# A change to a kernel

A Trainium2 kernel in raw Bass. Each change is traced through the code before it is run; then its result is given, and at the end why.

## The inputs

From the reference program:

~~~python
kernel_name = 'mk_gps_d1_gnn_r8_1d8c5e'
~~~

The reference program's inputs, by name, type and shape:

~~~text
x: float32 [2500, 1024]
src: int32 [42500]
dst: int32 [42500]
edge_weight: float32 [42500]
L0_gnn_W: float32 [1024, 1024]
L0_mix_Wq: float32 [1024, 1024]
L0_mix_bq: float32 [1024]
L0_mix_Wk: float32 [1024, 1024]
L0_mix_bk: float32 [1024]
L0_mix_Wv: float32 [1024, 1024]
L0_mix_bv: float32 [1024]
L0_mix_weights: float32 [16, 64, 64]
L0_ffn_w_gate: float32 [512, 1024]
L0_ffn_w_up: float32 [512, 1024]
L0_ffn_w_down: float32 [1024, 512]
~~~

## The kernel

This version passes the check below. Parts that the changes do not touch are left out, as marked.

~~~python
import numpy as np
import concourse.bass as bass
from concourse import mybir
F32 = mybir.dt.float32
F32R = mybir.dt.float32r
BF16 = mybir.dt.bfloat16
I32 = mybir.dt.int32
U32 = mybir.dt.uint32
ALU = mybir.AluOpType
ACT = mybir.ActivationFunctionType
AX = mybir.AxisListType
P = 128
NODES = 2500
EDGES = 42500
D = 1024
KT = D // P
# ... lines 17 to 19 left out
ROWS = 125
TILES = NODES // ROWS
GT = 4
GN = GT * ROWS
GROUPS = TILES // GT
LN_EPS = 1e-5
QUANT_EPS = 1e-5
ROUND = 1.5 * 2.0 ** 23
A_PITCH = 2560
CH_BLOCK = 8
PAIRS = CH_BLOCK // 2
FULL = EDGES // P
TAIL = EDGES - FULL * P
BLOCKS = (EDGES + P * CH_BLOCK - 1) // (P * CH_BLOCK)
CHUNKS = BLOCKS * CH_BLOCK
ROWS_C = CHUNKS
CT = ROWS_C // 4
KEYS_TILE = 14
WARM = 10
ALONE = 20
COLS = FULL + 1
NP = TILES // 2
HALF = TILES // 2
EXT = D + 2
HALF_ROW = D // 2
PITCH = P + 2
SLOTS = KT + 2
WIDE = SLOTS * PITCH
AGAIN = (3, 4)
WITH_SUM = (5, 8)
G_LEFT = [(0, "567"), (0, "0134"), (1, "1234"), (1, "567")]
G_RIGHT = [(2, "0246"), (2, "357"), (3, "345"), (4, "456"), (5, "567"), (6, "678"), (7, "789")]
LEFT_WIDTHS = tuple(4 * P if len(w) == 4 else 3 * PITCH for _, w in G_LEFT)
RIGHT_WIDTHS = tuple(4 * P if len(w) == 4 else 3 * PITCH for _, w in G_RIGHT)
LEFT_SCALES = [[(0, 390, 2.0)], [(0, 128, 1.0), (128, 512, 2.0)], [(0, 128, 1.0), (128, 512, 2.0)], [(0, 390, 2.0)]]
# ... lines 55 to 61 stand in the diff
GEV = [sum(len(s) for s in (LEFT_SCALES + RIGHT_SCALES)[:n + 1]) for n in range(NB)]
G_ITEMS = 2 * TILES
ITEMS = G_ITEMS + 4 * KT
EDGE_PLAN = [1] * TILES + [0, 0, 0, 0, 1, 1, 1, 1] + [0, 1, 1, 1, 1, 1, 0, 1] + [1] * KT \
    + [1, 1, 1, 1, 1, 1, 0, 0] + [4] + [2] * KT + [3, 3] + [3, 2] * (KT // 2) + [3, 3] + [4] * 18 + [0] * 2
STEP_Q, STEP_K, STEP_FOLD = TILES, TILES + 2 * KT, TILES + 4 * KT
STEP_T, STEP_W = STEP_FOLD + 1, STEP_FOLD + 1 + TILES
assert sum(EDGE_PLAN) == BLOCKS * PAIRS
SBUF_AT = 16640
SMALL_AT = SBUF_AT
KEYS_AT = SMALL_AT + 4096
W_AT = KEYS_AT + 5 * 4 * ROWS_C
S_AT = W_AT + 2 * 4 * KT * EXT
E_AT = S_AT + 2 * 4 * KT * WIDE
END_AT = 229368
CHUNK_OF = {(0, h): h - 1 for h in range(1, HALF)} | {(1, 1): 9, (1, 2): 10, (1, 9): 11}
STATS_PAIR, QUANT_PAIR = 3, 5
FULL_BLOCKS, LAST_ROWS = GN // 32, GN % 32
assert sorted(CHUNK_OF.values()) == list(range(12))
WEIGHTS_AT = (HALF + 2, HALF + 5, 2 * HALF + 3)
def split_rows(eng, dst, src, sem):
    cut = 112
    eng.dma_start(dst[0:cut], src[0:cut]).then_inc(sem, 16)
    eng.dma_start(dst[cut:ROWS], src[cut:ROWS]).then_inc(sem, 16)
def layer_kernel(nc, x, src, dst, edge_weight, W, Wq, bq, Wk, bk, Wv, bv, mix_w, w_gate, w_up, w_down, out):
    A = [nc.dram_tensor(f"A_dense{m}", (A_PITCH, A_PITCH), F32).ap() for m in range(2)]
    key_d = nc.dram_tensor("key_rows", (ROWS_C, P), F32).ap()
    ew_d = nc.dram_tensor("weight_rows", (ROWS_C, P), F32).ap()
    xnT_d = nc.dram_tensor("xnT", (TILES, P, KT, ROWS), F32).ap()
    wvT_d = nc.dram_tensor("wvT", (KT, P, D), F32).ap()
    z_d = nc.dram_tensor("z", (NODES, D), F32).ap()
    wT_d = nc.dram_tensor("ternary", (12, P, D), BF16).ap()
    cursor = {}
    def zone(label, at, end):
        cursor[label] = at
        def put(name, shape, dt=F32):
            size = 2 if dt == BF16 else 4
            here = cursor[label]
            cursor[label] = here + (int(np.prod(shape[1:])) * size + 31) // 32 * 32
            assert cursor[label] <= end, (name, cursor[label], end)
            return nc.alloc_sbuf_tensor_at(name, shape, dt, offset=here)
        return put
    small = zone("small", SMALL_AT, KEYS_AT)
    ident = small("ident", [P, P])
    ident16 = small("ident16", [P, P], BF16)
    earlier = small("earlier", [P, 2, P])
    eps = small("eps", [P, 1])
    neg_round = small("neg_round", [P, 1])
    bias = small("bias", [P, 2, KT, 2])
    squares = small("squares", [P, 2, KT])
    parts = small("parts", [P, 2, NB + 1])
# ... lines 113 to 118 stand in the diff
    wabs = small("wabs", [P, 12])
    wsum = small("wsum", [P, 3])
    wq_sc = small("wq_sc", [P, 3, 4])
    f_sc = small("f_sc", [P, GT])
    x_back = small("x_back", [P, TILES])
    g_back = small("g_back", [P, TILES])
    u_back = small("u_back", [P, TILES])
    h_sc = small("h_sc", [P, 3, 4])
    keys = zone("keys", KEYS_AT, W_AT)
    key = keys("key", [P, ROWS_C])
    ew = keys("ew", [P, ROWS_C])
    away = keys("away", [P, ROWS_C])
    wtot = keys("wtot", [P, ROWS_C])
    dup = keys("dup", [P, ROWS_C])
    cell = zone("cells", KEYS_AT + 2 * 4 * ROWS_C, W_AT)("cell", [P, ROWS_C], U32)
    late_keys = zone("late_keys", KEYS_AT + 4 * ROWS_C, W_AT)
    s_all = late_keys("s_all", [P, TILES, HEADS])
    Aside = zone("late_pair", KEYS_AT + 2 * 4 * ROWS_C, W_AT)("Aside", [P, 2, GN])
    assert cursor["late_keys"] <= KEYS_AT + 2 * 4 * ROWS_C
    wz = zone("W", W_AT, S_AT)
    WH = wz("WH", [P, KT, D], F32R)
    WL = wz("WL", [P, KT, D], F32R)
    raw = zone("W1", W_AT, S_AT)("raw", [P, 2 * KT, EXT])
    w1 = zone("W1r", W_AT + 4 * 4 * EXT, S_AT)
    XT = w1("XT", [P, GT, KT, ROWS])
    ring = zone("W1n", W_AT + 8 * 4 * EXT, S_AT)("ring", [P, 3, 2, WIDE], F32R)
    brow = zone("W1b", W_AT + 60 * D, S_AT)("brow", [P, D])
    X = zone("S1", S_AT, E_AT)("X", [P, TILES, D])
    split = zone("S2", S_AT, E_AT)("split", [P, KT, 2, WIDE], F32R)
    th = zone("S2t", S_AT, E_AT)
    TH = th("TH", [P, KT, D], F32R)
    TL = th("TL", [P, KT, D], F32R)
    bb = th("bb", [P, D])
    stage = th("stage", [P, 2, D])
    turned = th("turned", [P, D])
    S = zone("S3", S_AT, E_AT)("S", [P, TILES, D])
    e1 = zone("E1", E_AT, END_AT)
    keyrow = e1("keyrow", [P, 2, CH_BLOCK * P])
    ewrow = e1("ewrow", [P, 2, CH_BLOCK * P])
    junk = e1("junk", [P, 2, 7, P], BF16)
    at = cursor["E1"]
    e1g = zone("E1g", at, END_AT)
    Gs = e1g("Gs", [P, NB, 512])
    bd = e1g("bd", [P, KT, P])
    bdq = e1g("bdq", [P, KT, P])
    zeros = e1g("zeros", [P, A_PITCH // 5])
    e1k = zone("E1k", at, at + 4 * NB * 512)
    kT_sb = e1k("kT_sb", [P, 8, P])
# ... lines 167 to 181 stand in the diff
    fqb = e2b("fqb", [P, 2, D], BF16)
    bvb = zone("E2c", E_AT + 16 * D, late)("bvb", [P, D])
    rs_all = zone("S3r", S_AT + 4 * TILES * D, E_AT)("rs_all", [P, TILES, HEADS])
    row7 = zone("E2v", E_AT + 16 * D, END_AT)("row7", [P, D])
    w3 = zone("W3", W_AT, S_AT)
    wT = w3("wT", [P, 3, 4, D], BF16)
    SH = w3("SH", [P, 2, D], F32R)
    SL = w3("SL", [P, 2, D], F32R)
    zr = w3("zr", [P, GT, D])
    rc = w3("rc", [P, 2, D])
    e3 = zone("E3", E_AT, END_AT)
    Araw = e3("Araw", [P, 2, GN])
    AH = [e3(f"AH{i}", [P, GN], F32R) for i in range(2)]
    AL = [e3(f"AL{i}", [P, GN], F32R) for i in range(2)]
    SL1 = zone("E3s", cursor["E3"], E_AT + 16 * D)("SL1_first", [P, D], F32R)
    first_S = ((SH0, SL0), (SH1, SL1))
    e3w = zone("E3w", cursor["E3"] + 4 * 2 * D, cursor["E3"] + 12 * 2 * D)
    turned_at = cursor["E3"] + 12 * 2 * D
    sums_in = zone("E3t", turned_at, turned_at + 16 * D)("sums_in", [P, 16, D // 4])
    gwb = e3w("gwb", [P, 2, D])
    gqb = e3w("gqb", [P, 2, D], BF16)
    gTb = e3w("gTb", [P, 2, D], BF16)
    rq16 = e3("rq16", [P, TILES, D], BF16)
    s6 = zone("S6", S_AT, E_AT)
    rt = s6("rt", [P, 2, D])
    rqT = s6("rqT", [P, 2, KT, P], BF16)
    gate = s6("gate", [P, 2, INNER])
    hid = s6("hid", [P, 2, INNER])
    hq16 = s6("hq16", [P, 2, INNER], BF16)
# ... lines 211 to 213 left out
    def sums_of(g):
        return last_sums if isinstance(g, int) and g == GROUPS - 1 else sums_in
# ... lines 216 to 240 left out
    s_Azero = sems("s_Azero", 2)
# ... lines 242 to 250 left out
    s_f6 = sem("s_f6")
    s_fT = sems("s_fT", 2)
    s_fabs = sem("s_fabs")
    s_fb = sem("s_fb")
# ... lines 255 to 275 left out
    s_norm = sem("s_norm")
# ... lines 277 to 289 left out
    s_rstd = sem("s_rstd")
# ... lines 291 to 295 left out
    s_std = sem("s_std")
# ... lines 297 to 301 left out
    s_x = sems("s_x", NP)
    s_second = sem("s_second")
    s_xev = sems("s_xev", 2)
    s_xn = sem("s_xn")
# ... lines 306 to 328 left out
    s_bdq = sem("s_bdq")
# ... lines 330 to 340 left out
    def edge_pair(dve, pair, uses, block_slot, i):
# ... lines 342 to 344 left out
        for c in range(2):
            col = bass.ds(pair * 2 + c, 1)
            nc.vector.scalar_tensor_tensor(junk[:, slot, 2 * c:2 * c + 2, :].rearrange("p a n -> p (a n)"), row,
                                           key[:, col], wrow, ALU.is_equal, ALU.mult, accum_out=wtot[:, col])
        nc.vector.scalar_tensor_tensor(junk[:, slot, 4, :], row[:, 0:P], key[:, bass.ds(pair * 2, 1)],
                                       earlier[:, 1, :], ALU.is_equal, ALU.mult,
                                       accum_out=dup[:, bass.ds(pair * 2, 1)])
        nc.vector.scalar_tensor_tensor(junk[:, slot, 5:7, :].rearrange("p a n -> p (a n)"), row,
                                       key[:, bass.ds(pair * 2 + 1, 1)],
                                       earlier[:, :, :].rearrange("p a n -> p (a n)"), ALU.is_equal, ALU.mult,
                                       accum_out=dup[:, bass.ds(pair * 2 + 1, 1)]).then_inc(s_pair[slot], 1)
    def edge_flags(dve, b):
# ... lines 357 to 359 left out
        nc.vector.scalar_tensor_tensor(dup[:, cols], dup[:, cols], 1.0, away[:, cols], ALU.min, ALU.mult).then_inc(s_flags, 1)
# ... lines 361 to 391 left out
    v_rows = [zx[:, 0, :], zx[:, 1, :], keyrow[:, 0, :], keyrow[:, 1, :], ewrow[:, 0, :], ewrow[:, 1, :], row7[:, :],
              zx[:, 0, :]]
# ... lines 394 to 399 left out
    def bank_ready(eng, pos):
        if pos >= 8 + NB:
            eng.wait_ge(s_bs, pos - 8 - NB + 1)
        elif pos >= 8:
            eng.wait_ge(s_gev, GEV[pos - 8])
    def bank_done(eng, n, b):
        if b == (NR if n % 2 else NL) - 1:
            eng.wait_ge(s_gm, (TILES, G_ITEMS, G_ITEMS + KT, G_ITEMS + 2 * KT, G_ITEMS + 3 * KT, ITEMS)[n])
        else:
            eng.wait_ge(s_bank, n // 2 * (NB - 2) + (NL - 1 if n % 2 else 0) + b + 1)
# ... lines 410 to 416 left out
    def _(sp):
        def load_pair(p):
            split_rows(sp, X[:, 2 * p:2 * p + 2, :],
                       x[2 * p * ROWS:(2 * p + 2) * ROWS, :].rearrange("(t r) d -> r t d", r=ROWS), s_x[p])
        for t in range(2):
            split_rows(sp, X[:, t, :], x[t * ROWS:(t + 1) * ROWS, :], (s_x[0], s_second)[t])
# ... lines 423 to 437 left out
        for p in range(3, NP):
# ... lines 439 to 449 left out
        for i in range(GT):
            sp.wait_ge(s_xTout[i], 16 * GROUPS)
# ... lines 452 to 473 left out
        sp.wait_ge(s_bs, 2 * NB)
# ... lines 475 to 501 left out
        for t in range(TILES):
            next_tile(TILES + t)
            next_key_rows(STEP_W + t, STEP_W + t + 1)
            if t == 17:
                for i in range(2):
                    sp.wait_ge(s_Azero[i], 16 * A_PITCH // P)
# ... lines 508 to 518 left out
        def load_x(t, i):
            split_rows(sp, zx[:, i, :], x[bass.ds(t * ROWS, ROWS), :], s_zx[i])
# ... lines 521 to 530 left out
        def stage4_tile(h, i):
# ... lines 532 to 540 left out
            split_rows(sp, z_d[bass.ds(t * ROWS, ROWS), :], zx[:, i, :], s_xout[i])
# ... lines 542 to 562 left out
        with sp.Fori(WEIGHTS_AT[-1] + 1, GROUPS * HALF - 1) as hh:
            load_next_A(hh)
        for i in range(2):
            sp.wait_ge(s_hi5[i], GROUPS * HALF)
            sp.wait_ge(s_lo5[i], GROUPS * HALF)
            sp.wait_ge(s_pe5[i], GROUPS * HALF)
        sp.wait_ge(s_added, 192 * (GROUPS - 1))
# ... lines 570 to 582 left out
        for c in range(2):
            cols = slice(c * 512, (c + 1) * 512)
# ... lines 585 to 591 left out
    def _(pool):
# ... lines 593 to 606 left out
        STRIPS = A_PITCH // P
        def zero_strip(m, r):
            i = m * STRIPS + r
            if i >= 2:
                pool.wait_ge(s_Azero[i % 2], 16 * (i // 2))
            pool.dma_start(A[m][r * P:(r + 1) * P, :].rearrange("p (r c) -> p r c", r=5),
                           zeros[:, None, :].to_broadcast([P, 5, A_PITCH // 5])).then_inc(s_Azero[i % 2], 16)
# ... lines 614 to 628 left out
        pool.wait_ge(s_xn, 1)
        zero_strip(0, 0)
        pool.wait_ge(s_xn, 2)
        for t in (key, away):
            pool.iota(t[:, :], [[0, ROWS_C // 2], [1, 2]], base=A_PITCH - 2, channel_multiplier=A_PITCH,
# ... lines 634 to 637 left out
        for i in range(2):
            pool.wait_ge(s_Azero[i], 16 * (STRIPS // 2))
# ... lines 640 to 642 left out
        for i in range(2):
            pool.wait_ge(s_Azero[i], 16 * STRIPS)
# ... lines 645 to 665 left out
        def add_sums(g, n, blocks):
            first, last = n * 8, min(n * 8 + 8, FULL_BLOCKS)
            for a in blocks:
                cols = slice(a * 256, (a + 1) * 256)
# ... lines 670 to 687 left out
            pool.wait_ge(s_pe5[0], m + 1)
            add_sums(g, 0, (2, 3))
            pool.wait_ge(s_pe5[1], m + 1)
            pool.wait_ge(s_added, done + 64)
            rows_back(g, 0)
            add_sums(g, 1, (0, 1))
            pool.wait_ge(s_pe5[0], m + 3)
            add_sums(g, 1, (2, 3))
            pool.wait_ge(s_added, done + 192)
            rows_back(g, 1)
        for c in range(9):
            move_chunk(c)
        residual_rows(0)
        for c in range(9, 12):
            move_chunk(c)
        for g in range(1, GROUPS - 1):
            residual_rows(g)
        done = 192 * (GROUPS - 1)
        for d in range(GT):
            pool.wait_ge(s_r[d], GROUPS)
        add_sums(GROUPS - 1, 0, range(4))
        pool.wait_ge(s_added, done + 64)
        rows_back(GROUPS - 1, 0)
        add_sums(GROUPS - 1, 1, range(4))
        pool.wait_ge(s_added, done + 192)
        rows_back(GROUPS - 1, 1)
    @block.scalar
    def _(act):
        def deviations(a, b):
# ... lines 717 to 722 stand in the diff
                act.wait_ge(s_gm, n - 2)
            high, rows = by_slot(ring[0:ROWS, n % 3, 0, :]), by_block(X[0:ROWS, n % TILES, :])
            last = nc.scalar.activation(high[:, 0:KT, 0:P], rows, ACT.Copy)
            if n >= TILES:
                last = nc.scalar.activation(high[:, KT:SLOTS, 0:P], rows[:, AGAIN[0]:AGAIN[1] + 1, :], ACT.Copy)
            last.then_inc(s_hi, 1)
        def transposed_rows(n):
            act.wait_ge(s_xtr[n % 2], n // 2 + 1)
            if n >= GT:
                act.wait_ge(s_xTout[n % GT], n // GT * 16)
            nc.scalar.activation(XT[:, n % GT], by_block(two_banks(2 + n % 2))[:, :, 0:ROWS], ACT.Copy).then_inc(s_xev[n % 2], 1)
        def write_transposed(n):
            act.wait_ge(s_xev[n % 2], n // 2 + 1)
            act.dma_start(xnT_d[n].rearrange("p k r -> p (k r)"), XT[:, n % GT].rearrange("p k r -> p (k r)")).then_inc(s_xTout[n % GT], 16)
        def evacuate_gram(right, b):
            bank_done(act, right, b)
            for lo, hi, scale in (RIGHT_SCALES if right else LEFT_SCALES)[b]:
                pos = b + right * NL
                nc.scalar.activation(Gs[:, pos, lo:hi], PS[:, pos % 8, lo:hi], ACT.Copy, scale=scale).then_inc(s_gev, 1)
        act.wait_ge(s_const, 4)
        nc.scalar.activation(norms[:, 7, 0:1], eps[:, :], ACT.Sqrt)
        deviations(0, 1)
        high_of_rows(0)
        deviations(1, 2)
        for n in range(TILES):
            high_of_rows(n + 1)
# ... lines 749 to 754 stand in the diff
                act.wait_ge(s_tr0, 1)
                nc.scalar.activation(bd[:, :, :], by_block(two_banks(3)), ACT.Copy).then_inc(s_ev0, 1)
            if n == KEYS_TILE:
                for q in range(2):
                    act.wait_ge(s_tr0, q + 2)
                    nc.scalar.activation(kT_sb[0:CT, 4 * q:4 * q + 4, :], PS[0:CT, 4 + q, :].rearrange("p (b n) -> p b n", b=4),
                                         ACT.Copy).then_inc(s_ev0, 1)
                act.wait_ge(s_ev0, 3)
                for q, dram in ((0, key_d), (1, ew_d)):
                    act.dma_start(dram.rearrange("(b c) p -> c b p", c=CT), kT_sb[0:CT, 4 * q:4 * q + 4, :]).then_inc(s_kout, 16)
            if n == KEYS_TILE + 1:
                act.wait_ge(s_tr0, 4)
                act.wait_ge(s_pad, 4)
                nc.scalar.activation(bias[:, :, :, 0], PS[:, 6, 0:2 * KT].rearrange("p (m j) -> p m j", m=2),
                                     ACT.Copy).then_inc(s_ev0, 1)
        write_transposed(TILES - 1)
        high_of_rows(TILES + 1)
        act.wait_ge(s_kout, 32)
        for b in range(NL):
            evacuate_gram(0, b)
        for n in range(TILES + 2, G_ITEMS):
            high_of_rows(n)
        def high_of_weights(m, j):
            n = m * KT + j
            act.wait_ge(s_raw[0 if n < 4 else 1 if n < KT else 2], 32 + 16 * (4 if n < KT else KT))
            if m:
                act.wait_ge(s_gm, G_ITEMS + KT + j + 1)
            high, rows = by_slot(split[:, j, 0, :]), by_block(raw[:, n, 0:D])
            nc.scalar.activation(high[:, 0:KT, 0:P], rows, ACT.Copy)
            nc.scalar.activation(sum_columns(split[:, j, 0, :]), bias[:, m, j, 0:1].to_broadcast([P, 2]), ACT.Copy)
# ... lines 785 to 813 left out
        nc.scalar.activation(norms[:, 4, :], norms[:, 3, :], ACT.Exp, scale=-0.5).then_inc(s_norm, 1)
        act.wait_ge(s_bb, 1)
        nc.scalar.activation(bb[:, :], two_banks(3), ACT.Copy).then_inc(s_bb, 1)
        for t in range(TILES):
# ... lines 818 to 823 left out
            nc.scalar.activation(ex[0:ROWS, i, :], ex[0:ROWS, i, :], ACT.Exp).then_inc(s_ex[i], 1)
# ... lines 825 to 892 left out
        def deviation(g):
            act.wait_ge(s_rmv, g + 1)
            nc.scalar.activation(std[0:ROWS, 0:GT], group_mv[0:ROWS, :, 1], ACT.Sqrt, bias=eps[0:ROWS, :]).then_inc(s_std, 1)
        def integers(g, d):
            act.wait_ge(s_rq[d % 2], g * (GT // 2) + d // 2 + 1)
            nc.scalar.activation(rq16[0:ROWS, bass.ds(g * GT + d, 1), :].rearrange("p o n -> p (o n)"),
                                 rc[0:ROWS, d % 2, :], ACT.Identity, bias=neg_round[0:ROWS, :]).then_inc(s_rq16[d % 2], 1)
# ... lines 900 to 903 left out
        def high_beside_chunk(g, h):
# ... lines 905 to 909 left out
            if (g, h) in CHUNK_OF:
# ... lines 911 to 914 left out
                nc.scalar.activation(gqb[:, c % 2, :], gwb[:, c % 2, :], ACT.Identity, bias=neg_round[:, :]).then_inc(s_fq16[c % 2], 1)
# ... lines 916 to 934 left out
        with act.Fori(2, GROUPS) as g:
# ... lines 936 to 940 left out
        def silu_gate(t, i, m):
            act.wait_ge(s_acc[2 * i], GROUPS + m + 1)
            act.wait_ge(s_h[i], m)
            nc.scalar.activation(gate[0:ROWS, i, :], PS[0:ROWS, 2 * i, :], ACT.Silu,
                                 scale=g_back[0:ROWS, bass.ds(t, 1)]).then_inc(s_gate[i], 1)
        def ffn_tile(h, i):
            act.wait_ge(s_hq[i], h + 1)
            act.wait_ge(s_xtr[i], HALF + h)
            nc.scalar.activation(hq16[0:ROWS, i, :], hid[0:ROWS, i, :], ACT.Identity,
                                 bias=neg_round[0:ROWS, :]).then_inc(s_hq16[i], 1)
# ... lines 951 to 962 left out
        act.wait_ge(s_fb, 1)
        silu_gate(0, 0, 0)
        for t in range(TILES):
            if t == TILES - GT - 1:
                act.wait_ge(s_fb, 2)
            ffn_tile(t // 2, t % 2)
            if t == TILES - 4:
                transposed_x(1, HALF - 1)
            if t == STATS_AT[1]:
                deviation(GROUPS - 1)
            if t in ROUNDED_AT:
                integers(GROUPS - 1, ROUNDED_AT.index(t))
    @block.vector
    def _(dve):
        def pads(buf, n):
            return buf.bitcast(F32).rearrange("p a h (s n) -> p (a h) s n", n=PITCH)[:, :, :, P:PITCH]
        nc.vector.memset(pads(ring[:, :, :, :], 3), 0.0).then_inc(s_pad, 1)
        dve.wait_ge(s_pad, 1)
        for r in range(3):
            one = nc.vector.memset(sum_columns(ring[:, r, 0, :].bitcast(F32)), 1.0)
        one.then_inc(s_pad, 2)
        nc.vector.memset(bias[:, :, :, 1], 0.0).then_inc(s_pad, 1)
        def row_sums(a, b):
            dve.wait_ge((s_x[0], s_second)[a] if a < 2 else s_x[a // 2], 32)
            if a >= 4:
                dve.wait_ge(s_st, a - 2)
            for t in range(a, b):
                for c in range(2):
                    nc.vector.bn_stats(stats[0:ROWS, t % GT, c, :], X[0:ROWS, t, c * 512:(c + 1) * 512]).then_inc(s_stc, 1)
            dve.wait_ge(s_stc, 2 * b)
            for t in range(a, b):
# ... lines 994 to 1006 stand in the diff
            rows = by_block(X[0:ROWS, n % TILES, :])
            last = nc.vector.tensor_tensor(low[:, 0:KT, 0:P], rows, high[:, 0:KT, 0:P].bitcast(F32), ALU.subtract)
            if n >= TILES:
                last = nc.vector.tensor_tensor(low[:, KT:SLOTS, 0:P], rows[:, AGAIN[0]:AGAIN[1] + 1, :],
                                               high[:, KT:SLOTS, 0:P].bitcast(F32), ALU.subtract)
            last.then_inc(s_lo, 1)
        def edge_keys():
            dve.wait_ge(s_fill, 4)
            dve.wait_ge(s_edges, 64)
            nc.vector.scalar_tensor_tensor(key[:, 0:FULL], iedge[:, 0, 0:FULL], float(A_PITCH), iedge[:, 1, 0:FULL],
                                           ALU.mult, ALU.add).then_inc(s_key, 1)
            nc.vector.scalar_tensor_tensor(key[0:TAIL, FULL:FULL + 1], iedge[0:TAIL, 0, FULL:FULL + 1], float(A_PITCH),
                                           iedge[0:TAIL, 1, FULL:FULL + 1], ALU.mult, ALU.add).then_inc(s_key, 1)
            dve.wait_ge(s_key, 2)
            nc.vector.tensor_tensor(away[:, :], away[:, :], key[:, :], ALU.subtract).then_inc(s_key, 1)
        row_sums(0, 1)
        normalise(0, 1)
        row_sums(1, 2)
        low_of_rows(0)
        normalise(1, 2)
        low_of_rows(1)
        row_sums(2, 4)
        for a in range(2, TILES, 2):
            normalise(a, a + 2)
            if a == 2:
                low_of_rows(2)
            if a == KEYS_TILE - 4:
                edge_keys()
            if a + 2 < TILES:
# ... lines 1036 to 1055 left out
        def low_of_weights(m, j):
# ... lines 1057 to 1059 left out
            nc.vector.tensor_tensor(low[:, 0:KT, 0:P], rows, high[:, 0:KT, 0:P].bitcast(F32), ALU.subtract)
            nc.vector.tensor_tensor(sum_columns(split[:, j, 1, :]), bias[:, m, j, 0:1].to_broadcast([P, 2]),
                                    sum_columns(split[:, j, 0, :]).bitcast(F32), ALU.subtract)
            nc.vector.tensor_tensor(low[:, KT:SLOTS, 0:P], rows[:, AGAIN[0]:AGAIN[1] + 1, :],
                                    high[:, KT:SLOTS, 0:P].bitcast(F32), ALU.subtract).then_inc(s_lo, 1)
        def weigh(m, right):
            for b, n in enumerate(RIGHT_WIDTHS if right else LEFT_WIDTHS):
                bank_done(dve, 2 + 2 * m + right, b)
                at = b + right * NL
                o = PS[:, ((1 + m) * NB + at) % 8, 0:n]
                nc.vector.scalar_tensor_tensor(o, o, 1.0, Gs[:, at, 0:n], ALU.mult, ALU.mult,
                                               accum_out=parts[:, m, at:at + 1]).then_inc(s_bs, 1)
# ... lines 1072 to 1076 left out
        def sum_of_parts(m):
            dve.wait_ge(s_bs, (m + 1) * NB)
            dve.wait_ge(s_rs, 2)
            nc.vector.tensor_reduce(norms[:, 0, m:m + 1], parts[:, m, :], AX.X, ALU.add).then_inc(s_norm, 1)
        def scaled_maps(m):
# ... lines 1082 to 1085 left out
            for half in (slice(0, KT // 2), slice(KT // 2, KT)):
                nc.vector.tensor_scalar(bdqk[m][:, half].rearrange("p k n -> p (k n)"),
                                        bd[:, half].rearrange("p k n -> p (k n)"),
                                        norms[:, 2, m:m + 1], None, ALU.mult).then_inc(s_bdq, 1)
            nc.vector.tensor_tensor(norms[:, 3, m:m + 1], total, norms[:, 2, m:m + 1], ALU.mult).then_inc(s_norm, 1)
            dve.wait_ge(s_norm, n + 5)
            nc.vector.tensor_tensor(norms[:, 3, m:m + 1], norms[:, 3, m:m + 1], norms[:, 2, m:m + 1],
                                    ALU.mult).then_inc(s_norm, 1)
# ... lines 1094 to 1097 left out
        low_of_weights(1, KT - 1)
        for m in range(2):
            nc.vector.scalar_tensor_tensor(squares[:, m], bias[:, m, :, 0], float(NODES), bias[:, m, :, 0], ALU.mult, ALU.mult,
                                           accum_out=parts[:, m, NB:NB + 1]).then_inc(s_rs, 1)
        sum_of_parts(0)
        edges(STEP_Q + 2 * KT - 1)
        for j in range(KT):
            if j == 4:
                scaled_maps(0)
            edges(STEP_K + j)
        weigh(1, 0)
        for j in range(KT):
            edges(STEP_K + KT + j)
        weigh(1, 1)
        sum_of_parts(1)
        scaled_maps(1)
        def low_of_tile(i, m):
            dve.wait_ge(s_xth[i], m + 1)
            nc.vector.tensor_tensor(xtL[i][:, :, :], xt[:, i], xtH[i][:, :, :].bitcast(F32), ALU.subtract).then_inc(s_xtl[i], 1)
        for k in range(KT):
            dve.wait_ge(s_fh, k + 1)
            nc.vector.tensor_tensor(TL[:, k, :], two_banks(1 + k % 3), TH[:, k, :].bitcast(F32), ALU.subtract).then_inc(s_fl, 1)
            if k == 2:
                low_of_tile(0, 0)
        edges(STEP_FOLD)
        dve.wait_ge(s_norm, 13)
        nc.vector.tensor_scalar(norms[:, 5, :], norms[:, 4, :], HD ** -0.5, None, ALU.mult).then_inc(s_norm, 1)
        dve.wait_ge(s_norm, 14)
        nc.vector.tensor_tensor(norms[:, 6, 0:1], norms[:, 5, 0:1], norms[:, 5, 1:2], ALU.mult).then_inc(s_norm, 1)
        dve.wait_ge(s_norm, 15)
# ... lines 1128 to 1141 stand in the diff
            edges(STEP_T + t)
            dve.wait_ge(s_ex[i], t // 2 + 1)
            nc.vector.tensor_reduce(s_all[0:ROWS, t, :], ex[0:ROWS, i, :].rearrange("p (h n) -> p h n", h=HEADS), AX.X,
                                    ALU.add).then_inc(s_red[i], 1)
            j = t - V_TURN
            if 0 <= j < KT:
                dve.wait_ge(s_stage[j % 2], 32 + 16 * (KT // 2) + 16 * (j // 2) + 16)
                if j:
                    dve.wait_ge(s_vout, 64 * j)
                turn_blocks(turned[:, :], stage[:, j % 2, :]).then_inc(s_vtr, 1)
        for i in range(2):
            dve.wait_ge(s_red[i], PASS)
        nc.vector.tensor_scalar(s_all[0:ROWS], s_all[0:ROWS], norms[0:ROWS, 6, 0:1], None, ALU.mult).then_inc(s_rs, 1)
        def low_of_block(j):
            dve.wait_ge(s_vh, j + 1)
            nc.vector.tensor_tensor(v_columns(WL, j), v_by_row(j), v_columns(WH, j).bitcast(F32), ALU.subtract).then_inc(s_vl, 1)
        for t in range(TILES):
            i = t % 2
            if t == TILES - 1:
                for j in range(KT // 2):
                    low_of_block(j)
            low_of_tile(1 - i, PASS + t // 2 + i)
            edges(STEP_W + t)
        low_of_tile(1, 2 * HALF)
        for j in range(KT // 2, KT):
            low_of_block(j)
        for i in range(2):
            dve.wait_ge(s_Azero[i], 16 * A_PITCH // P)
        dve.wait_ge(s_rs, 3)
        nc.vector.reciprocal(rs_all[0:ROWS], s_all[0:ROWS]).then_inc(s_rs, 1)
        dve.wait_ge(s_rs, 4)
        dve.wait_ge(s_wT, 16)
        def stage4_tile(h, i):
# ... lines 1175 to 1179 left out
            for step, sums in enumerate((s_all, rs_all)):
                dve.wait_ge(s_vc, t * 3 + 1 + step)
                nc.vector.tensor_tensor(v_heads, v_heads, sums[0:ROWS, bass.ds(t, 1), :].rearrange("p o n -> p (o n)")[:, :, None]
                                        .to_broadcast([ROWS, HEADS, HD]), ALU.mult).then_inc(s_vc, 1)
            dve.wait_ge(s_vc, t * 3 + 3)
            dve.wait_ge(s_zx[i], h * 32 + 32)
            nc.vector.tensor_tensor(zx[0:ROWS, i, :], v, zx[0:ROWS, i, :], ALU.add).then_inc(s_z[i], 1)
# ... lines 1187 to 1197 left out
        nc.vector.tensor_reduce(wsum[:, :], wabs[:, :].rearrange("p (f a) -> p f a", f=3), AX.X, ALU.add).then_inc(s_fs, 1)
        stage4_tile(4, 1)
        dve.wait_ge(s_ftot, 1)
        nc.vector.tensor_scalar(wq_sc[:, :, 0], PS[:, 4, 0:3], 1.0 / (INNER * D), QUANT_EPS, ALU.mult, ALU.max).then_inc(s_fc, 1)
# ... lines 1202 to 1214 left out
        def low_of_sources(s, i, m):
            dve.wait_ge(s_s[i], m + 1)
            sh, sl = SH[0:ROWS, i, :], SL[0:ROWS, i, :]
            if isinstance(m, int) and m == 0:
                sh, sl = (b[0:ROWS, :] for b in first_S[i])
            nc.vector.tensor_tensor(sl, S[0:ROWS, bass.ds(s, 1), :].rearrange("p o n -> p (o n)"), sh.bitcast(F32), ALU.subtract)
            dve.wait_ge(s_hi5[i], m + 1)
            nc.vector.tensor_tensor(AL[i][0:ROWS, :], Araw[0:ROWS, i, :], AH[i][0:ROWS, :].bitcast(F32),
                                    ALU.subtract).then_inc(s_lo5[i], 1)
        def wait_banks(g, d):
            if d != ORDER[-1]:
                dve.wait_ge(s_acc[d], g + 1)
            else:
                dve.wait_ge(s_pe5[1], g * HALF + HALF)
        def turn_sums(g):
            for d in ORDER:
                wait_banks(g, d)
                nc.vector.transpose(sums_of(g)[:, :, 64 * d:64 * d + 64].rearrange("p c (b i) -> p b c i", b=2),
                                    PS[:, 2 * d:2 * d + 2, :].rearrange("p b (c j) -> p b c j", j=32)).then_inc(s_r[d], 1)
        def row_stats(g, tiles):
            for d in tiles:
                dve.wait_ge(s_back, 32 * (2 * g + d // 2 + 1))
                for c in range(2):
                    nc.vector.bn_stats(stats[0:ROWS, d, c, :], zr[0:ROWS, d, c * 512:(c + 1) * 512]).then_inc(s_stc, 1)
        def row_moments(g):
            dve.wait_ge(s_stc, 8 * GROUPS + g * 8 + 8)
            dve.sem_inc(s_pad, 1)
            for d in range(GT):
                last = nc.vector.bn_aggr(group_mv[0:ROWS, d, :], stats[0:ROWS, d, :, :].rearrange("p c n -> p (c n)"))
            last.then_inc(s_rmv, 1)
# ... lines 1245 to 1251 stand in the diff
            dve.wait_ge(s_rq16[i], g * (GT // 2) + d // 2)
            nc.vector.tensor_scalar(c, zr[0:ROWS, d, :], group_mv[0:ROWS, d, 0:1], rstd[0:ROWS, d:d + 1],
                                    ALU.subtract, ALU.mult).then_inc(s_c5, 1)
            dve.wait_ge(s_c5, g * GT + d + 1)
            nc.vector.tensor_reduce(f_sc[0:ROWS, d:d + 1], c, AX.X, ALU.max, apply_absolute_value=True).then_inc(s_f6, 1)
        def round_r(g, d):
            i, n = d % 2, (g * GT + d) * 4
            c, back = rc[0:ROWS, i, :], x_back[0:ROWS, bass.ds(g * GT + d, 1)]
            dve.wait_ge(s_f6, n + 1)
            nc.vector.tensor_scalar(back, f_sc[0:ROWS, d:d + 1], QUANT_EPS, 1.0 / 127.0, ALU.max, ALU.mult).then_inc(s_f6, 1)
            dve.wait_ge(s_f6, n + 2)
            dve.sem_inc(s_pad, 1)
            nc.vector.reciprocal(f_sc[0:ROWS, d:d + 1], back).then_inc(s_f6, 1)
            dve.wait_ge(s_f6, n + 3)
            nc.vector.tensor_scalar(c, c, f_sc[0:ROWS, d:d + 1], 127.0, ALU.mult, ALU.min).then_inc(s_f6, 1)
            dve.wait_ge(s_f6, n + 4)
            nc.vector.tensor_scalar(c, c, -128.0, ROUND, ALU.max, ALU.add).then_inc(s_rq[i], 1)
        for i in range(2):
            sum_of_blocks(i, 0)
            low_of_sources(i, i, 0)
        stage4_tile(9, 1)
        sum_of_blocks(0, 1)
        dve.wait_ge(s_fc, 3)
        def round_chunk(c):
            i, f = c % 2, c // 4
            dve.wait_ge(s_gw[i], c // 2 * 16 + 16)
            nc.vector.tensor_scalar(gwb[:, i, :], gwb[:, i, :], wq_sc[:, f:f + 1, 1], 1.0,
                                    ALU.mult, ALU.min).then_inc(s_fm, 1)
            dve.wait_ge(s_fm, c + 1)
# ... lines 1281 to 1297 left out
        def group(g, chunks=False, at_end=False):
            for h in range(HALF):
# ... lines 1300 to 1318 left out
                if 0 <= d < GT:
                    round_r(g - 1, d)
# ... lines 1321 to 1323 left out
        with dve.Fori(2, GROUPS - 1) as g:
            group(g)
        group(GROUPS - 1, at_end=True)
        def scales_back(tiles):
            nc.vector.tensor_scalar(u_back[0:ROWS, tiles], x_back[0:ROWS, tiles], wq_sc[0:ROWS, 1, 2:3], None, ALU.mult)
            nc.vector.tensor_scalar(g_back[0:ROWS, tiles], x_back[0:ROWS, tiles], wq_sc[0:ROWS, 0, 2:3], None,
                                    ALU.mult).then_inc(s_fb, 1)
        def hidden(h, i, at=None):
            t = h * 2 + i
            sc, hh = h_sc[0:ROWS, i if at is None else at, :], hid[0:ROWS, i, :]
# ... lines 1334 to 1337 left out
            nc.vector.scalar_tensor_tensor(hh, PS[0:ROWS, 2 * i + 1, :], u_back[0:ROWS, bass.ds(t, 1)], gate[0:ROWS, i, :],
                                           ALU.mult, ALU.mult).then_inc(s_h[i], 1)
            dve.wait_ge(s_h[i], h + 1)
            nc.vector.tensor_reduce(sc[:, 0:1], hh, AX.X, ALU.max, apply_absolute_value=True).then_inc(s_h6, 1)
            dve.wait_ge(s_h6, n + 1)
            nc.vector.tensor_scalar(sc[:, 0:1], sc[:, 0:1], QUANT_EPS, 1.0 / 127.0, ALU.max, ALU.mult).then_inc(s_h6, 1)
            dve.wait_ge(s_h6, n + 2)
            nc.vector.reciprocal(sc[:, 1:2], sc[:, 0:1]).then_inc(s_h6, 1)
            nc.vector.tensor_tensor(sc[:, 2:3], sc[:, 0:1], wq_sc[0:ROWS, 2, 2:3], ALU.mult).then_inc(s_h6, 1)
            dve.wait_ge(s_h6, n + 4)
            nc.vector.tensor_scalar(hh, hh, sc[:, 1:2], 127.0, ALU.mult, ALU.min).then_inc(s_h6, 1)
            dve.wait_ge(s_h6, n + 5)
            nc.vector.tensor_scalar(hh, hh, -128.0, ROUND, ALU.max, ALU.add).then_inc(s_hq[i], 1)
        def add_down(t, bank=4):
            h, i = divmod(t, 2)
            at = i if t + 1 < TILES else 2
            dve.wait_ge(s_uout[i], h * 32)
            if t < TILES - GT:
                dve.wait_ge(s_zx[i], ZX_END + h * 32 + 32)
                rows = rt[0:ROWS, i, :]
            else:
                rows = zr[0:ROWS, t - (TILES - GT), :]
            if t + 1 < TILES:
                dve.wait_ge(s_u[i], h + 1)
                nc.vector.scalar_tensor_tensor(fin[0:ROWS, i, :], PS[0:ROWS, bank:bank + 2, :].rearrange("p b n -> p (b n)"),
                                               h_sc[0:ROWS, at, 2:3], rows, ALU.mult, ALU.add).then_inc(s_z[i], 1)
            else:
                for c in range(2):
                    cols = slice(c * 512, (c + 1) * 512)
                    dve.wait_ge(s_u[i], h + 1 + c)
                    nc.vector.scalar_tensor_tensor(fin[0:ROWS, i, cols], PS[0:ROWS, bank + c, :], h_sc[0:ROWS, at, 2:3],
                                                   rows[:, cols], ALU.mult, ALU.add).then_inc(s_z[i], 1)
        dve.wait_ge(s_rq[1], (TILES - GT) // 2)
        scales_back(slice(0, TILES - GT))
        turn_sums(GROUPS - 1)
        dve.wait_ge(s_fb, 1)
        hidden(0, 0)
        for t in range(1, TILES - GT - 2):
            hidden(t // 2, t % 2)
            add_down(t - 1)
            if t in STATS_AT:
                half = STATS_AT.index(t)
                row_stats(GROUPS - 1, (2 * half, 2 * half + 1))
                if half:
                    row_moments(GROUPS - 1)
            if t == STATS_AT[1] + 1:
                inverse_deviation(GROUPS - 1)
            if t in ROUNDED_AT:
# ... lines 1386 to 1397 stand in the diff
            add_down(t, bank)
    @block.tensor
    def _(pe):
        def transposes(slot, rows):
            for k in range(KT):
                last = nc.tensor.transpose(by_block(two_banks(slot))[:, k, :], rows[:, k * P:(k + 1) * P], ident[:, :])
            return last
        def gram(n, hi, lo, first, last_one):
            right = n % 2
            segments, base = (G_RIGHT, NL) if right else (G_LEFT, 0)
            base += n // 2 * NB
            for b, (row, slots) in enumerate(segments):
                if first:
                    bank_ready(pe, base + b)
                cols = slice(row * PITCH, row * PITCH + P)
                rh, rl = window(hi, slots), window(lo, slots)
                o = PS[:, (base + b) % 8, 0:(RIGHT_WIDTHS if right else LEFT_WIDTHS)[b]]
                if slots == "0134":
                    o = o.rearrange("p (b a n) -> p b a n", b=2, n=P)
                elif len(slots) == 4 or slots == "357":
                    o = o.rearrange("p (a n) -> p a n", a=len(slots))
                nc.tensor.matmul(o, hi[:, cols], rl, start=first, stop=False)
                nc.tensor.matmul(o, lo[:, cols], rh, start=False, stop=False)
                last = nc.tensor.matmul(o, hi[:, cols], rh, start=False, stop=last_one)
                if last_one and b + 1 < len(segments):
                    last.then_inc(s_bank, 1)
            last.then_inc(s_gm, 1)
        pe.wait_ge(s_const, 6)
        for n in range(WARM):
            nc.tensor.matmul(PS[:, 0, 0:P], ident[:, :], ident[:, :], start=True, stop=True)
        pe.wait_ge(s_pad, 3)
        for n in range(TILES):
            pe.wait_ge(s_xn, n + 1)
# ... lines 1431 to 1433 left out
            for k in range(KT):
                last = nc.tensor.transpose(by_block(two_banks(2 + n % 2))[:, k, 0:ROWS], X[0:ROWS, n, k * P:(k + 1) * P],
# ... lines 1436 to 1476 left out
        def fold(k, m):
            for j in range(KT):
                if k == 0:
                    pe.wait_ge(s_bdq, 2 * m + 1 + j // (KT // 2))
                last = nc.tensor.matmul(by_block(two_banks(1 + k % 3))[:, j, :], raw[:, m * KT + j, k * P:(k + 1) * P],
                                        bdqk[m][:, j, :], start=m == 0 and j % (KT // 2) == 0, stop=m == 1,
# ... lines 1483 to 1485 left out
        pe.wait_ge(s_bs, 2 * NB - 5)
# ... lines 1487 to 1496 left out
        def map_of_bias():
            for j in range(KT):
                for m in range(2):
                    last = nc.tensor.matmul(by_block(two_banks(3))[:, j, :], bias[:, m, j, 0:1].to_broadcast([P, P]),
                                            bdqk[m][:, j, :], start=m == 0 and j % (KT // 2) == 0, stop=m == 1,
# ... lines 1502 to 1505 left out
        def tile_products(i, wh, wl, ready=None):
            for k in range(KT):
                if ready is not None:
                    pe.wait_ge(ready, k + 1)
                for c in range(2):
                    cols = slice(c * 512, (c + 1) * 512)
# ... lines 1512 to 1527 left out
        def half_products(i, c):
            cols = slice(c * 512, (c + 1) * 512)
# ... lines 1530 to 1570 left out
        def by_slice(i, sh, sl, d, first, last_one):
            for k in range(2 * d, 2 * d + 2):
                cols = slice(k * P, (k + 1) * P)
                last = product3(PS[:, k, 0:GN], sh[:, cols], sl[:, cols], AH[i][0:ROWS, :], AL[i][0:ROWS, :], first, last_one)
            return last
        def sources(g, i, m, first, last_one, ends=False):
            pe.wait_ge(s_lo5[i], m + 1)
            sh, sl = SH[0:ROWS, i, :], SL[0:ROWS, i, :]
            for d in ORDER:
# ... lines 1580 to 1584 left out
                if ends and d == ORDER[2]:
                    for n in range(2):
                        pe.wait_ge(s_rq16[n], (TILES - GT) // 2)
                    pe.wait_ge(s_r[ORDER[0]], GROUPS)
# ... lines 1589 to 1625 left out
        with pe.Fori(1, GROUPS - 1) as g:
            aggregate(g)
        aggregate(GROUPS - 1, True)
# ... lines 1629 to 1671 left out
        pe.wait_ge(s_r[2], GROUPS)
# ... lines 1673 to 1675 left out
        for d in (1, 3):
            pe.wait_ge(s_r[d], GROUPS)
# ... lines 1678 to 1713 left out
~~~

## The check

Each version is built for the chip and then run in the instruction-level simulator with its race detector on. The run must end, and the outputs must be finite and agree with the reference within bounds. A version can fail by a data race, a semaphore race, a deadlock, NaN or inf, wrong values, a read of memory that it has not written, or a refusal by the build. The simulator fills memory that was never written with NaN and refuses most reads of bytes that still belong to an earlier tile.

## Change 1, to the kernel above

~~~diff
--- before.py
+++ after.py
@@ -55,7 +55,7 @@
 RIGHT_SCALES = [[(0, 128, 2.0), (128, 256, 1.0), (256, 512, 2.0)], [(0, 390, 2.0)]] + [[(0, 128, 1.0), (128, 390, 2.0)]] * 5
 NORM_BANK = (5, 1)
 X_BANK = (0, 4)
-ROUNDED_AT = (8, 10, 12, 13)
+ROUNDED_AT = (8, 10, 12, 14)
 STATS_AT = (4, 6)
 NL, NR = len(LEFT_WIDTHS), len(RIGHT_WIDTHS)
 NB = NL + NR
@@ -113,6 +113,7 @@
     mv = small("mv", [P, TILES, 2])
     std = small("std", [P, TILES])
     rstd = small("rstd", [P, TILES])
+    shift = small("shift", [P, TILES])
     stats = small("stats", [P, GT, 2, 6])
     group_mv = small("group_mv", [P, GT, 2])
     norms = small("norms", [P, 8, 2])
@@ -167,15 +168,15 @@
     brows = e1k("brows", [P, 2, P])
     iedge = e1k("iedge", [P, 2, ROWS_C], I32)
     wst = e1k("wst", [P, D])
-    bdqk = (bdq, zone("E1f", at, END_AT)("bdk", [P, KT, P]))
     late = E_AT + 20 * D
     assert at <= late
-    ex = zone("E1x", late, END_AT)("ex", [P, 2, D])
-    zx = zone("E2x", late, END_AT)("zx", [P, 2, D])
-    e2 = zone("E2", cursor["E2x"], END_AT)
+    e2 = zone("E2", late, END_AT)
     xt = e2("xt", [P, 2, KT, ROWS])
     xtH, xtL = zip(*[[e2(f"xt{x}{i}", [P, KT, ROWS], F32R) for x in "HL"] for i in range(2)])
-    e2s = zone("E2s", cursor["E2x"], cursor["E2x"] + 4 * 4 * KT * ROWS)
+    bdqk = (bdq, zone("E1f", at + 4 * (NB * 512 - KT * P), END_AT)("bdk", [P, KT, P]))
+    zx = zone("E2x", cursor["E2"], END_AT)("zx", [P, 2, D])
+    ex = zone("E1x", cursor["E2"], END_AT)("ex", [P, 2, D])
+    e2s = zone("E2s", late, late + 4 * 4 * KT * ROWS)
     SH0, SL0, SH1 = [e2s(f"{n}_first", [P, D], F32R) for n in ("SH0", "SL0", "SH1")]
     e2b = zone("E2b", E_AT, END_AT)
     fwb = e2b("fwb", [P, 2, D])
@@ -717,6 +718,11 @@
             cols = slice(a, b)
             act.wait_ge(s_st, b)
             nc.scalar.activation(std[0:ROWS, cols], mv[0:ROWS, cols, 1], ACT.Sqrt, bias=eps[0:ROWS, :]).then_inc(s_std, 1)
+        def normalise_second(t):
+            act.wait_ge(s_rstd, t + 1)
+            act.wait_ge(s_xn, t)
+            nc.scalar.activation(X[0:ROWS, t, :], X[0:ROWS, t, :], ACT.Identity, scale=rstd[0:ROWS, t:t + 1],
+                                 bias=shift[0:ROWS, t:t + 1]).then_inc(s_xn, 1)
         def high_of_rows(n):
             act.wait_ge(s_xn, min(n, TILES - 1) + 1)
             if n >= 3:
@@ -749,6 +755,8 @@
             if n % 2 == 0 and n + 2 < TILES:
                 deviations(n + 2, n + 4)
             transposed_rows(n)
+            if n % 2 and n + 2 < TILES:
+                normalise_second(n + 2)
             if n:
                 write_transposed(n - 1)
             if n == 3:
@@ -994,13 +1002,17 @@
                 nc.vector.bn_aggr(mv[0:ROWS, t, :], stats[0:ROWS, t % GT, :, :].rearrange("p c n -> p (c n)")).then_inc(s_st, 1)
         def normalise(a, b):
             cols = slice(a, b)
-            n = b if b <= 2 else b // 2 + 1
-            dve.wait_ge(s_std, n)
+            dve.wait_ge(s_std, b if b <= 2 else b // 2 + 1)
+            n = b if b <= 2 else b - 1
             nc.vector.reciprocal(rstd[0:ROWS, cols], std[0:ROWS, cols]).then_inc(s_rstd, 1)
             dve.wait_ge(s_rstd, n)
-            for t in range(a, b):
-                nc.vector.tensor_scalar(X[0:ROWS, t, :], X[0:ROWS, t, :], mv[0:ROWS, t, 0:1], rstd[0:ROWS, t:t + 1],
-                                        ALU.subtract, ALU.mult).then_inc(s_xn, 1)
+            if b > 2:
+                t = a + 1
+                nc.vector.scalar_tensor_tensor(shift[0:ROWS, t:b], mv[0:ROWS, t, 0:1], -1.0, rstd[0:ROWS, t:b],
+                                               ALU.mult, ALU.mult).then_inc(s_rstd, 1)
+                dve.wait_ge(s_xn, a)
+            nc.vector.tensor_scalar(X[0:ROWS, a, :], X[0:ROWS, a, :], mv[0:ROWS, a, 0:1], rstd[0:ROWS, a:a + 1],
+                                    ALU.subtract, ALU.mult).then_inc(s_xn, 1)
         def low_of_rows(n):
             dve.wait_ge(s_hi, n + 1)
             high, low = (by_slot(ring[0:ROWS, n % 3, x, :]) for x in range(2))
@@ -1128,14 +1140,14 @@
         dve.wait_ge(s_bb, 2)
         for t in range(TILES):
             i = t % 2
-            if t == 0:
-                for c in range(2):
-                    dve.wait_ge(s_Azero[c], 16 * A_PITCH // P)
             low_of_tile(1 - i, t // 2 + i)
             if t < KT:
                 dve.wait_ge(s_w2h, t + 1)
                 nc.vector.tensor_tensor(WL[:, t, :], stage[:, t % 2, :], WH[:, t, :].bitcast(F32), ALU.subtract).then_inc(s_w2l, 1)
             dve.wait_ge(s_mm[i], t // 2 + 1)
+            if t == 1:
+                for c in range(2):
+                    dve.wait_ge(s_Azero[c], 16 * A_PITCH // P)
             if t >= 2:
                 dve.wait_ge(s_red[i], t // 2)
             nc.vector.tensor_tensor(ex[0:ROWS, i, :], two_banks(i)[0:ROWS], bb[0:ROWS, :], ALU.add).then_inc(s_ta[i], 1)
@@ -1245,7 +1257,7 @@
         def inverse_deviation(g):
             dve.wait_ge(s_std, g + NP + 2)
             nc.vector.reciprocal(rstd[0:ROWS, 0:GT], std[0:ROWS, 0:GT]).then_inc(s_rstd, 1)
-            dve.wait_ge(s_rstd, g + NP + 2)
+            dve.wait_ge(s_rstd, g + TILES + 1)
         def largest_r(g, d):
             i, c = d % 2, rc[0:ROWS, d % 2, :]
             n = (g * GT + d) * 4
@@ -1386,12 +1398,14 @@
                 round_r(GROUPS - 1, ROUNDED_AT.index(t))
             if t + 1 in ROUNDED_AT:
                 largest_r(GROUPS - 1, ROUNDED_AT.index(t + 1))
-        dve.wait_ge(s_f6, TILES * 4 - 1)
-        scales_back(slice(TILES - GT, TILES))
-        dve.wait_ge(s_fb, 2)
         for t in range(TILES - GT - 2, TILES - 2):
             hidden(t // 2, t % 2)
             add_down(t - 1)
+            if t == ROUNDED_AT[-1]:
+                round_r(GROUPS - 1, GT - 1)
+                dve.wait_ge(s_f6, TILES * 4 - 1)
+                scales_back(slice(TILES - GT, TILES))
+                dve.wait_ge(s_fb, 2)
         hidden(HALF - 1, 0)
         hidden(HALF - 1, 1, 2)
         for t, bank in ((TILES - 3, 4), (TILES - 2, 0), (TILES - 1, 2)):
~~~

### Trace

1. Diff in order:
 - `ROUNDED_AT` last entry 13→14.
 - New small tile `shift`.
 - E region re-laid: `xt`, `xtH/L` move to `late`; `zx`/`ex` move behind them; `bdk` moves to the end of `Gs`; `SH0/SL0/SH1_first` now start at `late`.
 - ACT gains `normalise_second(t)` (s_rstd, s_xn), called for odd n.
 - DVE `normalise` makes `shift` and normalises only tile a for later pairs.
 - The s_Azero wait moves from t==0, before `low_of_tile`, to t==1, before the `ex` write.
 - `inverse_deviation` waits g+TILES+1.
 - The last `round_r` and `scales_back` move into the second hidden/add_down loop.

2. Tail order. The first DVE loop runs t=1..13. At t=13, `t + 1 in ROUNDED_AT` gives `largest_r(4,3)`, which waits s_rq16[1] ≥ 9, supplied by ACT `integers` for d=1 at t=10. The second loop starts at 14: `hidden`, `add_down(13)`, `round_r(4,3)`. There n=76: largest makes 77, then 78, 79, 80, so the wait on 79 is met after `x_back` is written. `scales_back` brings s_fb to 2. ACT waits for that at t=15; at t=14 its `ffn_tile` needs only `hidden(14)`, which DVE issues before `round_r`. `hidden(16)` reads `u_back[16]` after the s_fb wait. No cycle appears in the printed lines.

3. Small zone in bytes: ident 512, ident16 256, earlier 1024, eps and neg_round 64, bias 128, squares 64, parts 96, mv 160, std/rstd/shift 288, stats 192, group_mv 32, norms 64, wabs 64, wsum 32, wq_sc 64, f_sc 32, three back tiles 288, h_sc 64. Total 3424 of 4096. It fits.

4. Counts of s_rstd: 1 and 2 from the first calls, then two per pair. For (2,4) the reciprocal makes 3 (wait b-1=3) and `shift` makes 4; for (18,20) they make 19 and 20. ACT t=3 waits 4, t=19 waits 20. `inverse_deviation(0)` then reaches 21 = 0+20+1. The s_std count is unchanged: b=4→3, b=20→11.

5. Can s_xn be met by the wrong increment? Tile 2 waits ≥2 and gives 3; ACT tile 3 waits `s_xn` ≥3 and gives 4; DVE tile 4 waits ≥4. The two engines alternate strictly, so every wait has one meaning. `shift` is -mean·rstd, read after s_rstd ≥ t+1, and scale and bias as [P,1] pointers are legal on ScalarE. x·rstd+shift is the same value. The same-engine read of rstd by the `shift` instruction has its semaphore wait.

6. Is there a deadlock in this pipeline? ACT n=1: high_of_rows(2) needs s_xn 3, given by DVE; transposed_rows(1); normalise_second(3). n=2: high_of_rows(3) needs 4, now present; deviations(4,6). DVE normalise(4,6) waits s_std 4 from n=2, which is later in ACT order than tile 3, so the added s_xn wait adds nothing to the cycle. n=17 normalises tile 19 and n=18 needs 20. The middle trips have the same form. PE waits n+1 before its transposes. This closes.

7. E offsets relative to `at` (E_AT+19968), with late = at+512. Gs 0–22528, bd to 26624, bdq to 30720, zeros to 32768. New: xt 512–8512, xtH0 to 12512, xtL0 to 16512, xtH1 to 20512, xtL1 to 24512, ex/zx 24512–32704, bdk 18432–22528. END leaves at+33080, so all fit.

8. bdk covers Gs positions 9 and 10. `scaled_maps(1)` follows `weigh(1, 1)` and `sum_of_parts(1)`, which waits s_bs 22, so Gs is dead. xtH1 and xtL1 cover bdk. The old xtH1 (24704–28704) already covered bdq, which PE reads in `map_of_bias` right up to the last j, so an ordering behind that product was needed before. DVE writes xtL1 after `s_bb` ≥ 2, which closes that one directly.

9. zeros (from 30720) is now under ex[1] (28608–32704), not xtL1. ex[1] is first written at t=1, after s_Azero ≥ 320 on both semaphores; 40 strips give 20×16=320 each. ex[0] covers bd and bdq only, dead by s_bb 2. The moved wait is placed correctly.

10. Stage 5 overlaps, relative to E_AT. Araw takes 4000 and AH/AL 8064, giving cursor 12064. gwb is 20256–28448, gqb to 32544, gTb to 36640, sums_in to 53024. zx moves from 20480–28672 to 44480–52672, into sums_in. Could `turn_sums(0)` overwrite zx while the z store reads it? DVE waits s_gw for chunks 0 and 1 in group 0, and those loads went into the old zx bytes, so they had to follow the store; the order carries over.

11. The first sources move from 28672–40960 to 20480–32768: SH0 20480–24576, SL0 24576–28672, SH1 28672–32768. So gwb[0] (20256–24352) lies on SH0 and gwb[1] (24352–28448) on SL0. Before, gwb lay on neither; it lay on zx. The chunk loads are unchanged. Their old duty was only to follow the zx store. What holds them behind PE's read of SH0/SL0 at m=0? DVE runs `low_of_sources(i, i, 0)` for both i, then `stage4_tile(9, 1)`, whose add precedes the last zx store. That orders the writes of the first sources, but PE's read ends only with s_pe5[0] ≥ 1, and nothing in the last z tile depends on that. The printed SP lines wait for s_pe5 only at GROUPS*HALF. The early loads are left out, so an s_pe5 wait there is possible, but the old layout did not need one.

12. gqb[0] (28448–30496) now lies on SH1, so ACT's chunk write at (0,1) needs s_pe5[1] ≥ 1; it formerly needed s_pe5[0] for SH0. Those lines are left out too. First sources over xt/xtH0/xtL0 keep the same relative aliasing, and SL1_first is unchanged.

13. Weighing: the row-normalisation split, the space and the moved waits hold. The weak place is the chunk load into gwb over SH0/SL0_first while PE may still read them, since the loader is unchanged and the old layout asked only for zx to be free. If that wait is missing, a data race is met first. The forecast leans to that race, with real uncertainty from the left-out loads.

Verdict before the run: it fails with a data race (chance of passing: 46 in 100).

### Result

The version passed the check. It also gave the right result on a Trainium2 chip.

## Why change 1 passed

A near version failed with a data race:

~~~text
RaceCondition: Single-core race (core 0)
WRITE(bdk_110) without proper synchronization with prior op READ(bd_98) which is DVE instruction #439, but this WRITE is only synchronized with DVE instructions through #438.
Prior Instruction I-4936 : DVE TensorScalarPtr wait:S[s_norm]>=10 out=[dt.float32@bdk_110_set:[[1024, 128], [1, 512]]] in=[dt.float32@bd_98_set:[[1024, 128], [1, 512]], dt.float32@norms_63_set+5:[[16, 128], [1, 1]]] op0=AluOpType.mult reverse0=False op1=AluOpType.bypass reverse1=False apply_transpose=False is_tensor_scalar_addr=False is_scalar_tensor_tensor=False is_tensor_tensor_scan=False negate_second_output=False  update:S[s_bdq]++1
[cut]
~~~

From that version to this one:

~~~diff
--- before.py
+++ after.py
@@ -174,5 +174,5 @@
     xt = e2("xt", [P, 2, KT, ROWS])
     xtH, xtL = zip(*[[e2(f"xt{x}{i}", [P, KT, ROWS], F32R) for x in "HL"] for i in range(2)])
-    bdqk = (bdq, zone("E1f", cursor["E2"] - 4 * KT * P, END_AT)("bdk", [P, KT, P]))
+    bdqk = (bdq, zone("E1f", at + 4 * (NB * 512 - KT * P), END_AT)("bdk", [P, KT, P]))
     zx = zone("E2x", cursor["E2"], END_AT)("zx", [P, 2, D])
     ex = zone("E1x", cursor["E2"], END_AT)("ex", [P, 2, D])
~~~

The easiest place to break was the address of `bdk` in the crowded E region. Relative to `at`, `Gs` fills 0 to 22528 and `bd` 22528 to 26624. The line `zone("E1f", at + 4 * (NB * 512 - KT * P), END_AT)` puts `bdk` at 18432 to 22528, ending exactly where `bd` starts. The `Gs` bytes beneath are dead: `scaled_maps(1)` follows `sum_of_parts(1)`, which waits `s_bs` for 22.

The near version used `cursor["E2"] - 4 * KT * P`, which is 20416 to 24512. Its second half, 22464 to 24512, lay over the first half of `bd`, 22528 to 24576. In `scaled_maps(1)` the first `tensor_scalar` (I-4936, DVE #439) reads that half of `bd`. The next one, with no wait between, writes `bdk`, synchronised only through #438.

The deciding rule is the checker's, from the message: issue order on DVE does not order a write behind an earlier DVE read. The later owners also hold: `xtL1` is written after `s_bb` reaches 2, and `ex[1]`, over `zeros`, after both `s_Azero` reach 320.

The trace in hindsight. Step 11 misled the forecast. Its byte sums are right: `gwb` now lies on `SH0_first` and `SL0_first`. But "the old layout did not need one" was used to suggest that the load has no order behind PE's reads. That a layout does not need a wait does not show that the wait is absent; the printed code gave an overlap, not an unordered pair. The run found no race there. Step 12 named the like doubt for `gqb` over `SH1_first`, and it too showed no failure.

Step 10 was loose the other way: "the order carries over" from chunk loads was inferred, since the issue of those loads is not printed. Step 8 tested `bdk` against `Gs`, PE and `xtL1` but never against `bd`, the neighbour that `scaled_maps` reads while writing `bdk`. Step 7's own figures, `bdk` ending and `bd` starting at 22528, would have closed it. The counts of steps 3, 4 and 9 recount correctly.

To carry over. When a buffer is moved over dead bytes, compare its range with the inputs of the very loop that writes it, since successive Vector instructions without a wait are not ordered for the checker. A new overlap over dead bytes is a data race only once an unordered pair has been shown.
